# A change to a kernel

A Trainium2 kernel in Tile for eight cores. Each change is traced through the code before it is run; then its result is given, and at the end why.

## The inputs

From the reference program:

~~~python
kernel_name = 'mk_metaformer_d1_conv_nchw768_r4_2f63f2'
_drawn_inputs = setup_float32
def setup_float32(seed: int=0):
    np.random.seed(seed)
    _w = jnp.asarray
    def _rec_inputs():
        import jax
        import jax.numpy as jnp
        _gk = jax.random.key(0)
        x = -0.0002221 + 1 * jax.random.normal(jax.random.fold_in(_gk, 1), (8, 192, 16, 16), jnp.float32)
        return x
    x = _rec_inputs()
    def _L0_conv_setup():
        import jax, jax.numpy as jnp
        import numpy as np
        K = 7
        PAD = K // 2
        EPS = 1e-12
        def _offsets():
            offs = []
            offs += [(i, i) for i in range(K)]
            offs += [(i, K // 2) for i in range(K)]
            offs += [(i, K - 1 - i) for i in range(K)]
            offs += [(K // 2, i) for i in range(K)]
            return offs
        key = jax.random.key(0)
        k1, k2, k3 = jax.random.split(key, 3)
        B, C, H, W = (8, 192, 16, 16)
        OUT_C = 192
        feature = jax.random.normal(k1, (B, C, H, W), dtype=jnp.float32)
        conv_w = jax.random.normal(k2, (OUT_C, C + 4 * K), dtype=jnp.float32) * 0.02
        conv_b = jax.random.normal(k3, (OUT_C,), dtype=jnp.float32) * 0.02
        return {'feature': feature, 'conv_w': conv_w, 'conv_b': conv_b}
    _L0_conv_all = _L0_conv_setup()
    _L0_conv_in = {k: v for k, v in _L0_conv_all.items() if k in ('conv_w', 'conv_b')}
    del _L0_conv_all
    def _L0_ffn_setup():
        import jax, jax.numpy as jnp
        import numpy as np
        E = 8
        TOP_K = 2
        CAP_RATIO = 1.2
        key = jax.random.key(0)
        k1, k2, k3, k4 = jax.random.split(key, 4)
        B, L, D, H = (2, 512, 192, 512)
        x = jax.random.normal(k1, (B, L, D), dtype=jnp.float32)
        Wg = jax.random.normal(k2, (D, E), dtype=jnp.float32) * 0.02
        W1 = jax.random.normal(k3, (E, D, 2 * H), dtype=jnp.float32) * 0.02
        W2 = jax.random.normal(k4, (E, H, D), dtype=jnp.float32) * 0.02
        return {'x': x, 'Wg': Wg, 'W1': W1, 'W2': W2}
    _L0_ffn_all = _L0_ffn_setup()
    _L0_ffn_in = {k: v for k, v in _L0_ffn_all.items() if k in ('Wg', 'W1', 'W2')}
    del _L0_ffn_all
    return {'x': x, 'L0_conv_conv_w': _L0_conv_in['conv_w'], 'L0_conv_conv_b': _L0_conv_in['conv_b'], 'L0_ffn_Wg': _L0_ffn_in['Wg'], 'L0_ffn_W1': _L0_ffn_in['W1'], 'L0_ffn_W2': _L0_ffn_in['W2']}
def setup_float32(seed=0):
    import zlib
    import numpy as np
    out = dict(_drawn_inputs(seed))
    spreads = {}
    factors = {'L0_conv_conv_b': 2.894, 'L0_ffn_Wg': 5.361, 'L0_ffn_W1': 4.639, 'L0_ffn_W2': 4.642}
    for name, (base, spread) in spreads.items():
        noise = np.random.default_rng([zlib.crc32(name.encode()), seed]).standard_normal(out[name].shape)
        drawn = base * np.exp(spread * noise) if base else spread * noise
        out[name] = jnp.asarray(drawn.astype(out[name].dtype))
    for name, factor in factors.items():
        out[name] = (out[name] * factor).astype(out[name].dtype)
    return out
def setup_inputs():
    return {k: jnp.asarray(v).astype(jnp.bfloat16) for k, v in setup_float32(0).items()}
~~~

## The kernel

This version passes the check below.

~~~python
import numpy as np
import concourse.bass as bass
from concourse import mybir
from concourse.libnrt import PhysicalAddress, get_dma_mask_from_physical, logical_to_physical_core_id
F32 = mybir.dt.float32
BF16 = mybir.dt.bfloat16
U32 = mybir.dt.uint32
ALU = mybir.AluOpType
ACTF = mybir.ActivationFunctionType
POOL = mybir.EngineType.Pool
SP = mybir.EngineType.SP
ORDERED = {mybir.EngineType.PE, mybir.EngineType.DVE, mybir.EngineType.Activation, POOL}
B, C, HW = 8, 192, 256
E, H = 8, 512
CAP = 307
PAD = 52
S = 96
ND = 2
GROUPS = [list(range(8))]
def input_shard_spec():
    return {"x": (("core_a", "core_b", "hbm"), None, None, None)}
def offsets():
    K = 7
    o = [(i, i) for i in range(K)] + [(i, 3) for i in range(K)]
    o += [(i, K - 1 - i) for i in range(K)] + [(3, i) for i in range(K)]
    return [(r - 3, c - 3) for r, c in o]
def valid_table():
    t = np.zeros((128, 2, 28), np.float32)
    for blk in range(2):
        for p in range(128):
            h, w = divmod(blk * 128 + p, 16)
            for k, (dr, dc) in enumerate(offsets()):
                t[p, blk, k] = 0 <= h + dr < 16 and 0 <= w + dc < 16
    return t.reshape(128, 56)
def kernel(tc, ins, outs):
    nc = tc.nc
    x, out = ins["x"], outs[0]
    cw_d, cb_d = ins["L0_conv_conv_w"], ins["L0_conv_conv_b"]
    wg_d, w1_d, w2_d = ins["L0_ffn_Wg"], ins["L0_ffn_W1"], ins["L0_ffn_W2"]
    vt_d = nc.inline_tensor(valid_table(), name="valid_tab")
    with (
        tc.sbuf_pool(name="c", bufs=1) as cp,
        tc.sbuf_pool(name="wk", bufs=3) as wk,
        tc.psum_pool(name="ps", bufs=1) as ps,
        tc.manual_schedule(engines=ORDERED),
    ):
        def bank(i, shape, dtype, name):
            return ps.tile(shape, dtype, name=name, tag=f"b{i}")
        xc = cp.tile([96, 2, 256], BF16, name="xc")
        nc.sync.dma_start(xc[:], x[0].rearrange("(j p) h w -> p j (h w)", p=96))
        cw = cp.tile([96, 2, 220], BF16, name="cw")
        nc.scalar.dma_start(cw[:], cw_d.rearrange("(j p) c -> p j c", p=96))
        wcT = cp.tile([29, 192], BF16, name="wcT")
        nc.sync.dma_start(wcT[28:29, :], cb_d.rearrange("(a c) -> a c", a=1))
        vt = cp.tile([128, 2, 28], F32, name="vt")
        nc.sync.dma_start(vt[:], vt_d[:, :].rearrange("p (b k) -> p b k", b=2))
        w1, w2 = [], []
        def load_expert(e):
            a = cp.tile([128, 3, 512], BF16, name=f"w1_{e}")
            for hlf in range(2):
                nc.sync.dma_start(a[64 * hlf:64 * hlf + 64],
                                  w1_d[e, :, 512 * hlf:512 * hlf + 512].rearrange("(j p) f -> p j f", p=64))
            b = cp.tile([128, 4, 192], BF16, name=f"w2_{e}")
            nc.sync.dma_start(b[:], w2_d[e].rearrange("(p b) d -> p b d", b=4))
            w1.append(a)
            w2.append(b)
        wg = cp.tile([128, 2, 8], BF16, name="wg")
        load_expert(0)
        for e in range(1, E):
            load_expert(e)
            if e == 1:
                nc.sync.dma_start(wg[:, 0, :], wg_d[0:128, :])
                nc.sync.dma_start(wg[0:64, 1, :], wg_d[128:192, :])
        spin = cp.tile([1, 1], F32, name="spin")
        nc.vector.memset(spin[:], 0.0)
        nc.scalar.activation(spin[:], spin[:], ACTF.Silu)
        shift = cp.tile([128, 384], BF16, name="shift")
        nc.vector.memset(shift[:], 1.0)
        nc.gpsimd.affine_select(shift[:], shift[:], [[-1, 384]], ALU.is_equal, 0.0, base=128, channel_multiplier=1)
        ident = shift[:, 128:256]
        prods = cp.tile([96, 13, 2, PAD + 256], BF16, name="prods")
        nc.vector.memset(prods[:, :, :, 0:PAD], 0.0)
        neg1 = cp.tile([96, 96], BF16, name="neg1")
        nc.vector.memset(neg1[:], -1.0)
        cen = cp.tile([96, 96], BF16, name="cen")
        nc.vector.tensor_scalar(cen[:], ident[:96, :96], 192.0, -1.0, op0=ALU.mult, op1=ALU.add)
        ones = cp.tile([128, 256], BF16, name="ones")
        nc.vector.memset(ones[:], 1.0)
        mh = cp.tile([128, 4], F32, name="mh")
        nc.vector.memset(mh[:], -0.5)
        corrT = [cp.tile([29, 128], BF16, name=f"corrT{b}") for b in range(2)]
        for b in range(2):
            nc.vector.memset(corrT[b][:], 1.0)
        nc.gpsimd.memset(prods[:, :, :, PAD + 204:PAD + 256], 0.0)
        lo = cp.tile([128, 2, 256], BF16, name="lo")
        nc.gpsimd.memset(lo[:, :, 192:256], 0.0)
        iota8 = cp.tile([128, 8], F32, name="iota8")
        nc.gpsimd.iota(iota8[:], [[1, 8]], base=0, channel_multiplier=0, allow_small_or_imprecise_dtypes=True)
        def spin_pe(n, i):
            idle = bank(i, [128, 256], F32, "idle")
            for _ in range(n):
                nc.tensor.matmul(idle[:], ones[:, 0:128], ones[:], start=True, stop=True)
        cps = [bank(i, [96, 256], F32, f"cps{i}") for i in range(2)]
        for j in range(2):
            for i in range(2):
                nc.tensor.matmul(cps[j][:], (cen if i == j else neg1)[:], xc[:, i, :], start=(i == 0), stop=(i == 1))
        cc_ = cp.tile([96, 2, 256], BF16, name="cc_")
        nc.scalar.mul(cc_[:, 0, :], cps[0][:], 1.0 / 192)
        nc.vector.tensor_scalar(cc_[:, 1, :], cps[1][:], 1.0 / 192, None, op0=ALU.mult)
        for j in range(2):
            nc.scalar.activation(prods[:, 12, j, PAD:PAD + 256], cps[j][:], ACTF.Square, scale=1.0 / 192)
        WT = cp.tile([96, 2, 192], BF16, name="WT")
        wps = bank(3, [96, 2, 192], BF16, "wps")
        for oj in range(2):
            for j in range(2):
                nc.tensor.transpose(wps[:, j, 96 * oj:96 * oj + 96], cw[:, oj, 96 * j:96 * j + 96], ident[:96, :96])
        nc.scalar.copy(WT[:], wps[:])
        wcps = bank(4, [28, 192], BF16, "wcps")
        for oj in range(2):
            nc.tensor.transpose(wcps[:, 96 * oj:96 * oj + 96], cw[:, oj, 192:220], ident[:96, :96])
        X = [bank(i, [128, 192], F32, f"X{i}") for i in (2, 6)]
        for blk in range(2):
            for j in range(2):
                nc.tensor.matmul(X[blk][:, 96 * j:96 * j + 96], xc[:, j, 128 * blk:128 * blk + 128], ident[:96, :96],
                                 start=(j == 0), stop=True, skip_group_check=True)
        R0 = bank(5, [128, 4], F32, "R0")
        def window(k, n0, j):
            return prods[:, k, j, PAD + n0:PAD + n0 + 128]
        for blk in range(2):
            for j in range(2):
                nc.tensor.matmul(R0[:, 2 + blk:3 + blk], xc[:, j, 128 * blk:128 * blk + 128], ones[:96, 0:1],
                                 start=(j == 0), stop=(j == 1))
        for blk in range(2):
            for j in range(2):
                nc.tensor.matmul(R0[:, blk:blk + 1], window(12, 128 * blk, j), ones[:96, 0:1],
                                 start=(j == 0), stop=(j == 1))
        offs = offsets()
        flat = [dr * 16 + dc for dr, dc in offs]
        half = [(o, s) for o, s in enumerate(flat) if s > 0]
        index = {dd: o for o, dd in enumerate(offs)}
        pooled = [2, 5]
        def product(k):
            o, s = half[k]
            eng = nc.gpsimd if k in pooled else nc.vector
            eng.tensor_tensor(prods[:, k, :, PAD:PAD + 256 - s], cc_[:, :, 0:256 - s], cc_[:, :, s:256], ALU.mult)
        corr = [bank(1, [128, 28], F32, "corr0"), bank(5, [128, 28], F32, "corr1")]
        def product_sums(k, blk):
            o, s = half[k]
            neg = index[(-offs[o][0], -offs[o][1])]
            for col, n0 in ((o, 128 * blk), (neg, 128 * blk - s)):
                for j in range(2):
                    nc.tensor.matmul(corr[blk][:, col:col + 1], window(k, n0, j), ones[:96, 0:1],
                                     start=(j == 0), stop=(j == 1))
        def centre_sums(blk):
            for j in range(2):
                nc.tensor.matmul(corr[blk][:, 3:28:7], window(12, 128 * blk, j), ones[:96, 0:4],
                                 start=(j == 0), stop=(j == 1))
        order = [k for k in range(12) if k not in pooled]
        product(pooled[0])
        for k in order[:4]:
            product(k)
        pw = cp.tile([128, 2, 2], F32, name="pw")
        rq = cp.tile([128, 2, 2], F32, name="rq")
        nc.vector.tensor_scalar(pw[:, 0, :], R0[:, 0:2], 1.0 / 192, 1e-6, op0=ALU.mult, op1=ALU.add)
        nc.vector.tensor_copy(pw[:, 1, :], R0[:, 0:2])
        nc.gpsimd.tensor_tensor(rq[:].rearrange("p a b -> p (a b)"), pw[:].rearrange("p a b -> p (a b)"), mh[:],
                                ALU.pow)
        nm = cp.tile([128, 2], F32, name="nm")
        nc.vector.tensor_scalar(nm[:], R0[:, 2:4], -1.0 / 192, None, op0=ALU.mult)
        product(pooled[1])
        for k in order[4:8]:
            product(k)
        r = rq[:, 0, :]
        q = cp.tile([128, 2, 1], F32, name="q")
        qb = cp.tile([128, 2], BF16, name="qb")
        nrm = cp.tile([128, 2], F32, name="nrm")
        qv = cp.tile([128, 2, 28], F32, name="qv")
        nc.vector.scalar_tensor_tensor(q[:, :, 0], r, 1e12, rq[:, 1, :], ALU.mult, ALU.min)
        nc.vector.tensor_tensor(nrm[:], r, nm[:], ALU.mult)
        nc.vector.tensor_copy(qb[:], q[:, :, 0])
        product(order[8])
        nc.vector.tensor_tensor(qv[:], vt[:], q[:].to_broadcast([128, 2, 28]), ALU.mult)
        product(order[9])
        wsp = bank(3, [128, 192], F32, "wsp")
        for j in range(2):
            nc.tensor.matmul(wsp[:], ones[:96, 0:128], WT[:, j, :], start=(j == 0), stop=(j == 1))
        WX = bank(0, [128, 2, 192], F32, "WX")
        for blk in range(2):
            for j in range(2):
                nc.tensor.matmul(WX[:, blk, :], xc[:, j, 128 * blk:128 * blk + 128], WT[:, j, :],
                                 start=(j == 0), stop=(j == 1))
        centre_sums(0)
        for k in order[:5] + pooled[:1]:
            product_sums(k, 0)
        centre_sums(1)
        for k in order[:3]:
            product_sums(k, 1)
        ws = cp.tile([128, 192], F32, name="ws")
        nc.scalar.copy(ws[:], wsp[:])
        nc.scalar.copy(wcT[0:28, :], wcps[:])
        rwx = [cp.tile([128, 192], F32, name=f"rwx{b}") for b in range(2)]
        rws = [cp.tile([128, 192], F32, name=f"rws{b}") for b in range(2)]
        for blk in range(2):
            nc.scalar.mul(rwx[blk][:], WX[:, blk, :], rq[:, 0, blk:blk + 1])
            nc.scalar.mul(rws[blk][:], ws[:], nrm[:, blk:blk + 1])
            nc.gpsimd.tensor_tensor(rwx[blk][:], rwx[blk][:], rws[blk][:], ALU.add)
        for k in order[5:8]:
            product_sums(k, 0)
        qh = cp.tile([128, 2, 28], F32, name="qh")
        def shifted_q(blk, i):
            qs = bank(i, [128, 28], F32, "qs")
            for o, s in enumerate(flat):
                cross = s > 0 if blk == 0 else s < 0
                near = 128 + s
                far = s if blk == 0 else 256 + s
                nc.tensor.matmul(qs[:, o:o + 1], shift[:, near:near + 128], qb[:, blk:blk + 1], start=True,
                                 stop=not cross, skip_group_check=True)
                if cross:
                    nc.tensor.matmul(qs[:, o:o + 1], shift[:, far:far + 128], qb[:, 1 - blk:2 - blk], start=False,
                                     stop=True, skip_group_check=True)
            nc.vector.tensor_tensor(qh[:, blk, :], qs[:], qv[:, blk, :], ALU.mult)
        shifted_q(0, 7)
        for k in order[8:] + pooled[1:]:
            product_sums(k, 0)
        acc = cp.tile([128, 2, 192], F32, name="acc")
        st = cp.tile([128, 2, 6], F32, name="st")
        mv = cp.tile([128, 2, 2], F32, name="mv")
        r2 = [cp.tile([128, 1], F32, name=f"r2{b}") for b in range(2)]
        nmr = cp.tile([128, 2, 1], F32, name="nmr")
        xln = cp.tile([128, 2, 192], F32, name="xln")
        hh = [cp.tile([128, 256], BF16, name=f"hh{b}") for b in range(2)]
        xT = cp.tile([128, 3, 256], BF16, name="xT")
        lT = cp.tile([128, 2, 256], BF16, name="lT")
        corrm = [cp.tile([128, 28], BF16, name=f"corrm{b}") for b in range(2)]
        def corr_scale(blk):
            nc.vector.tensor_tensor(corrm[blk][:], corr[blk][:], qh[:, blk, :], ALU.mult)
        def corr_turn(blk):
            cT = bank(4 - blk, [28, 128], BF16, "cT")
            nc.tensor.transpose(cT[:], corrm[blk][:], ident)
            nc.scalar.copy(corrT[blk][0:28, :], cT[:])
        def corr_conv(blk):
            nc.tensor.matmul(X[blk][:], corrT[blk][:], wcT[:], start=False, stop=True, skip_group_check=True)
        def y_sum(blk):
            nc.vector.tensor_tensor(acc[:, blk, :], X[blk][:], rwx[blk][:], ALU.add)
        def y_stats(blk):
            nc.vector.bn_stats(st[:, blk, :], acc[:, blk, :])
            y_var(blk)
        def y_var(blk):
            nc.vector.bn_aggr(mv[:, blk, :], st[:, blk, :])
            nc.vector.tensor_scalar(r2[blk][:], mv[:, blk, 1:2], 1e-5, None, op0=ALU.add)
            nc.gpsimd.tensor_tensor(r2[blk][:], r2[blk][:], mh[:, 0:1], ALU.pow)
        def normalize(blk):
            for cols, src in ((slice(0, 192), slice(0, 192)), (slice(192, 256), slice(0, 64))):
                nc.vector.tensor_scalar(hh[blk][:, cols], acc[:, blk, src], mv[:, blk, 0:1], r2[blk][:],
                                        op0=ALU.subtract, op1=ALU.mult)
        def to_channels(blk, i):
            xTp = bank(i, [128, 3, 128], BF16, "xTp")
            for j in range(3):
                nc.tensor.transpose(xTp[:, j, :], hh[blk][:, 64 * j:64 * j + 128], ident)
            nc.vector.tensor_copy(xT[:, :, 128 * blk:128 * blk + 128], xTp[:])
        def low_parts(blk):
            nc.vector.scalar_tensor_tensor(nmr[:, blk, :], mv[:, blk, 0:1], -1.0, r2[blk][:], ALU.mult, ALU.mult)
            nc.scalar.activation(xln[:, blk, :], acc[:, blk, :], ACTF.Identity, bias=nmr[:, blk, :],
                                 scale=r2[blk][:])
            nc.gpsimd.tensor_tensor(lo[:, blk, 0:192], xln[:, blk, :], hh[blk][:, 0:192], ALU.subtract)
        def low_to_channels(blk):
            lTp = bank(5 + blk, [128, 2, 128], BF16, "lTp")
            for j in range(2):
                nc.tensor.transpose(lTp[:, j, :], lo[:, blk, 128 * j:128 * j + 128], ident)
            nc.scalar.copy(lT[:, :, 128 * blk:128 * blk + 128], lTp[:])
        nc.gpsimd.memset(wg[64:128, 1, :], 0.0)
        below = cp.tile([8, 8], BF16, name="below")
        nc.gpsimd.memset(below[:], 2.0)
        nc.gpsimd.affine_select(below[:], below[:], [[1, 8]], ALU.is_gt, 0.0, base=0, channel_multiplier=-1)
        tri = cp.tile([128, 128], BF16, name="tri")
        nc.gpsimd.memset(tri[:], 2.0)
        nc.gpsimd.affine_select(tri[:], tri[:], [[1, 128]], ALU.is_ge, 0.0, base=0, channel_multiplier=-1)
        nc.gpsimd.affine_select(tri[:], tri[:], [[1, 128]], ALU.not_equal, 1.0, base=0, channel_multiplier=-1)
        twos = cp.tile([128, 128], BF16, name="twos")
        nc.gpsimd.memset(twos[:], 2.0)
        slots = cp.tile([128, S], BF16, name="slots")
        nc.gpsimd.iota(slots[:], [[2, S]], base=1, channel_multiplier=0, allow_small_or_imprecise_dtypes=True)
        pid = nc.gpsimd.partition_id()
        lower = cp.tile([8, 1, 128], BF16, name="lower")
        nc.gpsimd.tensor_copy(lower[:], below[:, bass.ds(pid, 1)].unsqueeze(2).to_broadcast([8, 1, 128]))
        lgs = cp.tile([128, 2, 8], F32, name="lgs")
        mx = cp.tile([128, 2, 8], F32, name="mx")
        mi = cp.tile([128, 2, 8], U32, name="mi")
        mif = cp.tile([128, 2, 2, 1], F32, name="mif")
        oh = cp.tile([128, 4, 8], BF16, name="oh")
        ohv = oh[:].rearrange("p (b k) e -> p b (k e)", b=2)
        mine = cp.tile([1, 16], BF16, name="mine")
        every = cp.tile([8, 16], BF16, name="every")
        ohw = cp.tile([128, 4, 8], F32, name="ohw")
        wt = cp.tile([128, 2, 8], F32, name="wt")
        def logits():
            lg = bank(7, [128, 2, 8], F32, "lg")
            for blk in range(2):
                cols = slice(128 * blk, 128 * blk + 128)
                for j in range(2):
                    nc.tensor.matmul(lg[:, blk, :], xT[:, 2 * j, cols], wg[:, j, :], start=(j == 0), stop=False)
                for j in range(2):
                    nc.tensor.matmul(lg[:, blk, :], lT[:, j, cols], wg[:, j, :], start=False, stop=(j == 1))
            return lg
        def route(lg):
            nc.vector.tensor_copy(lgs[:], lg[:])
            for blk in range(2):
                nc.vector.max(mx[:, blk, :], lgs[:, blk, :])
            for blk in range(2):
                nc.vector.max_index(mi[:, blk, :], mx[:, blk, :], lgs[:, blk, :])
            nc.vector.tensor_copy(mif[:].rearrange("p b k o -> p b (k o)"), mi[:, :, 0:2])
            nc.vector.tensor_tensor(oh[:], iota8[:].unsqueeze(1).to_broadcast([128, 4, 8]),
                                    mif[:].rearrange("p b k o -> p (b k) o").to_broadcast([128, 4, 8]), ALU.is_equal)
        def counts():
            cntp = bank(7, [1, 16], F32, "cntp")
            for blk in range(2):
                nc.tensor.matmul(cntp[:], ones[:, 0:1], ohv[:, blk, :], start=(blk == 0), stop=(blk == 1))
            nc.scalar.copy(mine[:], cntp[:])
            with tc.collective(replica_groups=GROUPS, shared_outs=[every[:]], sems=1, stream="cnt") as cc:
                (recv,) = cc.sems
                inc = cc.remote_dma_broadcast_einops(every[:], mine[:], remote_sem=recv, repeat="R p f -> S (R p) f")
                cc.wait_inc(recv, inc, acquire=[every[:]])
        def route_weights():
            dd = cp.tile([128, 2, 1], F32, name="dd")
            nc.gpsimd.tensor_tensor(dd[:], mx[:, :, 0:1], mx[:, :, 1:2], ALU.subtract)
            th = cp.tile([128, 2, 1], F32, name="th")
            nc.scalar.activation(th[:], dd[:], ACTF.Tanh, scale=0.5)
            w12 = cp.tile([128, 2, 2, 1], F32, name="w12")
            nc.gpsimd.tensor_scalar(w12[:, :, 0, :], th[:], 0.5, 0.5, op0=ALU.mult, op1=ALU.add)
            nc.gpsimd.tensor_scalar(w12[:, :, 1, :], th[:], -0.5, 0.5, op0=ALU.mult, op1=ALU.add)
            nc.gpsimd.tensor_tensor(ohw[:], oh[:], w12[:].rearrange("p b k o -> p (b k) o").to_broadcast([128, 4, 8]),
                                    ALU.mult)
        rank = cp.tile([128, 2, 16], F32, name="rank")
        ranks = cp.tile([128, 2, 8], F32, name="ranks")
        wtb = cp.tile([128, 2, 8], BF16, name="wtb")
        flag = cp.tile([1, 1], U32, name="flag")
        def rank_tokens():
            rk = bank(7, [128, 2, 16], F32, "rk")
            for blk in range(2):
                nc.tensor.matmul(rk[:, blk, :], tri[:], ohv[:, blk, :], start=True, stop=(blk == 0))
                if blk:
                    nc.tensor.matmul(rk[:, blk, :], twos[:], ohv[:, 0, :], start=False, stop=True)
            nc.vector.tensor_copy(rank[:], rk[:])
            nc.vector.tensor_tensor(ranks[:], rank[:, :, 0:8], rank[:, :, 8:16], ALU.add)
        def overflow_flag():
            n8 = cp.tile([1, 8], F32, name="n8")
            top = cp.tile([1, 8], F32, name="top")
            nc.vector.tensor_tensor(n8[:], mine[:, 0:8], mine[:, 8:16], ALU.add)
            nc.vector.max(top[:], n8[:])
            nc.vector.tensor_copy(flag[:], top[:, 0:1])
        def capacity():
            low = bank(7, [128, 16], F32, "low")
            nc.tensor.matmul(low[:], lower[:, 0, :], every[:], start=True, stop=True)
            pos = cp.tile([128, 2, 16], F32, name="pos")
            nc.vector.tensor_tensor(pos[:], rank[:], low[:].unsqueeze(1).to_broadcast([128, 2, 16]), ALU.add)
            kw = cp.tile([128, 2, 16], F32, name="kw")
            nc.vector.scalar_tensor_tensor(kw[:], pos[:], float(2 * CAP - 1),
                                           ohw[:].rearrange("p (b k) e -> p b (k e)", b=2), ALU.is_le, ALU.mult)
            nc.vector.tensor_tensor(wt[:], kw[:, :, 0:8], kw[:, :, 8:16], ALU.add)
            nc.vector.tensor_copy(wtb[:], wt[:])
        fin = cp.tile([128, 2, 192], BF16, name="fin")
        oT = cp.tile([96, 2, 256], BF16, name="oT")
        land = cp.tile([96, 8, 2, 256], BF16, name="land")
        acts, ups = {}, {}
        def up_mm(e, parts, rhs, n, banks):
            ups[e] = []
            for (h0, h1), (gi, ui) in zip(parts, banks):
                g = bank(gi, [128, h1 - h0, n], F32, "g")
                u = bank(ui, [128, h1 - h0, n], F32, "u")
                ups[e].append((h0, h1, g, u))
                for hb in range(h0, h1):
                    for j in range(3):
                        for hlf, dst in ((1, u), (0, g)):
                            pp = slice(64 * hlf, 64 * hlf + 64)
                            nc.tensor.matmul(dst[:, hb - h0, :], w1[e % E][pp, (j + hlf) % 3, hb:512:4], rhs(pp, j),
                                             start=(j == 0), stop=(j == 2), tile_position=(64 * hlf, 0))
            acts[e] = wk.tile([128, 4, n], BF16, name="act", tag=f"act{n}", bufs=4)
        def silu(e):
            for i, (h0, h1, g, u) in enumerate(ups[e]):
                n = u.shape[2]
                sg = wk.tile([128, h1 - h0, n], BF16, name="sg", tag=f"sg{n}", bufs=4)
                nc.scalar.activation(sg[:], u[:], ACTF.Silu)
                ups[e][i] = (h0, h1, g, sg)
        def mult(e):
            for h0, h1, g, sg in ups.pop(e):
                nc.vector.tensor_tensor(acts[e][:, h0:h1, :], g[:], sg[:], ALU.mult)
        def up_all(d, gi, ui):
            cols = slice(128 * (d // E), 128 * (d // E) + 128)
            up_mm(d, [(0, 4)], lambda pp, j: xT[pp, j, cols], 128, [(gi, ui)])
        def down_all(d, y):
            for hb in range(4):
                nc.tensor.matmul(y, acts[d][:, hb, :], w2[d % E][:, hb, :], start=(hb == 0), stop=(hb == 3))
        pick = [cp.tile([128, 2, S], BF16, name=f"pick{e}") for e in range(E)]
        xg, put, outp = {}, {}, []
        def pick_slots(e):
            for blk in range(2):
                nc.vector.tensor_scalar(pick[e][:, blk, :], slots[:], ranks[:, blk, e:e + 1], None, op0=ALU.is_equal)
        def gather(e):
            xp = bank(2, [128, 3, S], F32, "xp")
            for j in range(3):
                for blk in range(2):
                    nc.tensor.matmul(xp[:, j, :], hh[blk][:, 64 * j:64 * j + 128], pick[e][:, blk, :],
                                     start=(blk == 0), stop=(blk == 1))
            pp = bank(7, [S, 2, 128], BF16, "pp")
            for blk in range(2):
                nc.tensor.transpose(pp[:, blk, :], pick[e][:, blk, :], ident)
            xg[e] = wk.tile([128, 3, S], BF16, name="xg", tag="xg", bufs=3)
            nc.vector.tensor_copy(xg[e][:], xp[:])
            put[e] = wk.tile([S, 2, 128], BF16, name="put", tag="put", bufs=4)
            nc.scalar.copy(put[e][:], pp[:])
        def up(e, parts=1):
            i = e % 2
            if parts == 1:
                up_mm(e, [(0, 4)], lambda pp, j: xg[e][pp, j, :], S, [(i, 3 + i)])
            else:
                up_mm(e, [(0, 2), (2, 4)], lambda pp, j: xg[e][pp, j, :], S, [(i, 3 + i), (1 - i, 4 - i)])
        yps, yss = {}, {}
        def down(e, half=None):
            d0, d1 = (0, 192) if half is None else (96 * half, 96 * half + 96)
            if not half:
                yss[e] = wk.tile([S, 192], BF16, name="ys", tag="ys", bufs=3)
                ws = wk.tile([S, 1], F32, name="ws", tag="ws", bufs=3)
                yps[e] = ws
            y = bank(5, [S, 256], F32, "y")
            if not half:
                for blk in range(2):
                    nc.tensor.matmul(y[:, 200:201], pick[e][:, blk, :], wtb[:, blk, e:e + 1],
                                     start=(blk == 0), stop=(blk == 1))
            for hb in range(4):
                nc.tensor.matmul(y[:, 0:d1 - d0], acts[e][:, hb, :], w2[e][:, hb, d0:d1],
                                 start=(hb == 0), stop=(hb == 3))
            if not half:
                nc.scalar.copy(yps[e][:], y[:, 200:201])
            nc.scalar.mul(yss[e][:, d0:d1], y[:, 0:d1 - d0], yps[e][:])
        def scatter(e, half=None):
            d = slice(0, 192) if half is None else slice(96 * half, 96 * half + 96)
            if not outp:
                outp.append(bank(6, [128, 2, 192], F32, "outp"))
            for blk in range(2):
                nc.tensor.matmul(outp[0][:, blk, d], put[e][:, blk, :], yss[e][:, d],
                                 start=(e == ND and blk == 0), stop=(e == E - 1), skip_group_check=True)
        ov = out.rearrange("b (j p) h w -> p b j (h w)", p=96)
        def finish(j, i):
            d = slice(96 * j, 96 * j + 96)
            nc.vector.tensor_tensor(fin[:, :, d], outp[0][:, :, d], acc[:, :, d], ALU.add)
            oTp = bank(i, [96, 2, 128], BF16, "oTp")
            for blk in range(2):
                nc.tensor.transpose(oTp[:, blk, :], fin[:, blk, d], ident)
            nc.scalar.copy(oT[:, j, :], oTp[:].rearrange("p b n -> p (b n)"))
        def give():
            with tc.collective(replica_groups=GROUPS, shared_outs=[land[:]], sems=2, stream="out") as cc:
                for arm in tc.SwitchCoreId([POOL, SP], n=128):
                    rank_ = arm.logical % 8
                    root = logical_to_physical_core_id(arm.logical - rank_, arm.node_id_4)
                    pa = PhysicalAddress.from_phys(root, node_id=arm.node_id_4)
                    mask = get_dma_mask_from_physical(arm.pa.phys, root)
                    if rank_:
                        for j in range(2):
                            cc.remote_dma(land[:, rank_, j, :], oT[:, j, :], remote_sem=cc.sems[j], pid=pa.pnc,
                                          routing_id=pa.rid, dma_engine_mask=mask)
                    else:
                        cc.wait_entry_barrier(synchronizes=[land[:]])
                        n = sum(get_dma_mask_from_physical(
                            logical_to_physical_core_id(arm.logical + k, arm.node_id_4), root).bit_count()
                            for k in range(1, 8))
                        for j in range(2):
                            nc.sync.dma_start(ov[:, 0, j, :], oT[:, j, :])
                            cc.wait_inc(cc.sems[j], n, acquire=[land[:, :, j, :]])
                            nc.sync.dma_start(ov[:, 1:8, j, :], land[:, 1:8, j, :])
        corr_scale(0)
        for k in order[3:6] + pooled[:1]:
            product_sums(k, 1)
        corr_turn(0)
        shifted_q(1, 3)
        corr_conv(0)
        y_sum(0)
        for k in order[6:] + pooled[1:]:
            product_sums(k, 1)
        corr_scale(1)
        spin_pe(2, 7)
        y_stats(0)
        corr_turn(1)
        spin_pe(2, 7)
        corr_conv(1)
        spin_pe(3, 7)
        normalize(0)
        y_sum(1)
        nc.vector.bn_stats(st[:, 1, :], acc[:, 1, :])
        to_channels(0, 7)
        spin_pe(3, 4)
        y_var(1)
        low_parts(0)
        up_all(0, 0, 3)
        silu(0)
        normalize(1)
        to_channels(1, 7)
        low_to_channels(0)
        up_all(1, 1, 4)
        low_parts(1)
        mult(0)
        silu(1)
        up_all(8, 2, 3)
        mult(1)
        low_to_channels(1)
        silu(8)
        lg = logits()
        up_all(9, 0, 4)
        route(lg)
        mult(8)
        silu(9)
        counts()
        rank_tokens()
        route_weights()
        mult(9)
        pick_slots(2)
        pick_slots(3)
        yd = cp.tile([128, 4, 192], F32, name="yd")
        for i, d in enumerate((0, 1, 8, 9)):
            y = bank(5 + i % 2, [128, 192], F32, "yd")
            down_all(d, y[:])
            nc.scalar.copy(yd[:, i, :], y[:])
        gather(2)
        gather(3)
        pick_slots(4)
        up(2)
        silu(2)
        mult(2)
        gather(4)
        pick_slots(5)
        up(3)
        silu(3)
        overflow_flag()
        capacity()
        mult(3)
        tmp = cp.tile([128, 192], F32, name="tmp")
        for i, d in enumerate((0, 1, 8, 9)):
            nc.gpsimd.tensor_scalar(tmp[:], yd[:, i, :], wt[:, d // E, d % E:d % E + 1], None, op0=ALU.mult)
            nc.gpsimd.tensor_tensor(acc[:, d // E, :], acc[:, d // E, :], tmp[:], ALU.add)
        for e in range(4, E - 1):
            down(e - 2)
            if e + 1 < E:
                gather(e + 1)
            if e > 4:
                scatter(e - 3)
            if e + 2 < E:
                pick_slots(e + 2)
            up(e)
            silu(e)
            mult(e)
        more = nc.values_load(flag[0:1, 0:1], engines=[mybir.EngineType.PE, mybir.EngineType.DVE,
                                                       mybir.EngineType.Activation], min_val=0, max_val=256)
        down(E - 3)
        scatter(E - 4)
        up(E - 1, parts=2)
        with tc.If(more > S):
            wo = cp.tile([128, 2, 8], F32, name="wo")
            nc.vector.scalar_tensor_tensor(wo[:], ranks[:], float(2 * S), wt[:], ALU.is_gt, ALU.mult)
            for blk in range(2):
                for e in range(ND, E):
                    pass
        silu(E - 1)
        mult(E - 1)
        down(E - 2)
        scatter(E - 3)
        down(E - 1, 0)
        down(E - 1, 1)
        scatter(E - 2)
        scatter(E - 1, 0)
        finish(0, 3)
        scatter(E - 1, 1)
        finish(1, 4)
        give()
~~~

## The check

Each version is built for the chip and then run in the instruction-level simulator with its race detector on. The run must end, and the outputs must be finite and agree with the reference within bounds. A version can fail by a data race, a semaphore race, a deadlock, NaN or inf, wrong values, a read of memory that it has not written, or a refusal by the build. The simulator fills memory that was never written with NaN and refuses most reads of bytes that still belong to an earlier tile. Tile gives a tile its slot at its first write; tiles of one tag take their slots in the order in which the code first writes them, while other ready work may be reordered; a deadlock over slots is found when the kernel is built. The race detector takes semaphore waits and drains, with what follows from them, as order. Queue order serves between TensorE's matmuls and transposes, except in the row-tile case below; on another engine it does not order a compute instruction's write after an earlier compute instruction's read, whatever the distance. It also counts as data races, when nothing orders them, two engines on one PSUM bank and 32-partition quadrant, reads included; two matmuls from different row tiles of one tiling mode into one bank and quadrant; and two Pool instructions in which different Q7 cores both read or both write the same 16 partitions, the cores being counted from each operand's start partition. A wait on an engine's compute instruction covers its earlier compute instructions. Most reads of SBUF or PSUM bytes last written under another tensor's name are refused, padding included.

## Change 1, to the kernel above

~~~diff
--- before.py
+++ after.py
@@ -10,11 +10,12 @@
 POOL = mybir.EngineType.Pool
 SP = mybir.EngineType.SP
 ORDERED = {mybir.EngineType.PE, mybir.EngineType.DVE, mybir.EngineType.Activation, POOL}
+BRANCH = {mybir.EngineType.PE, mybir.EngineType.DVE, mybir.EngineType.Activation}
 B, C, HW = 8, 192, 256
 E, H = 8, 512
 CAP = 307
 PAD = 52
-S = 96
+S = 64
 ND = 2
 GROUPS = [list(range(8))]
 def input_shard_spec():
@@ -250,6 +251,7 @@
             nc.vector.tensor_scalar(r2[blk][:], mv[:, blk, 1:2], 1e-5, None, op0=ALU.add)
             nc.gpsimd.tensor_tensor(r2[blk][:], r2[blk][:], mh[:, 0:1], ALU.pow)
         def normalize(blk):
+            nc.vector.scalar_tensor_tensor(nmr[:, blk, :], mv[:, blk, 0:1], -1.0, r2[blk][:], ALU.mult, ALU.mult)
             for cols, src in ((slice(0, 192), slice(0, 192)), (slice(192, 256), slice(0, 64))):
                 nc.vector.tensor_scalar(hh[blk][:, cols], acc[:, blk, src], mv[:, blk, 0:1], r2[blk][:],
                                         op0=ALU.subtract, op1=ALU.mult)
@@ -259,7 +261,6 @@
                 nc.tensor.transpose(xTp[:, j, :], hh[blk][:, 64 * j:64 * j + 128], ident)
             nc.vector.tensor_copy(xT[:, :, 128 * blk:128 * blk + 128], xTp[:])
         def low_parts(blk):
-            nc.vector.scalar_tensor_tensor(nmr[:, blk, :], mv[:, blk, 0:1], -1.0, r2[blk][:], ALU.mult, ALU.mult)
             nc.scalar.activation(xln[:, blk, :], acc[:, blk, :], ACTF.Identity, bias=nmr[:, blk, :],
                                  scale=r2[blk][:])
             nc.gpsimd.tensor_tensor(lo[:, blk, 0:192], xln[:, blk, :], hh[blk][:, 0:192], ALU.subtract)
@@ -358,7 +359,6 @@
                                            ohw[:].rearrange("p (b k) e -> p b (k e)", b=2), ALU.is_le, ALU.mult)
             nc.vector.tensor_tensor(wt[:], kw[:, :, 0:8], kw[:, :, 8:16], ALU.add)
             nc.vector.tensor_copy(wtb[:], wt[:])
-        fin = cp.tile([128, 2, 192], BF16, name="fin")
         oT = cp.tile([96, 2, 256], BF16, name="oT")
         land = cp.tile([96, 8, 2, 256], BF16, name="land")
         acts, ups = {}, {}
@@ -385,7 +385,7 @@
             for h0, h1, g, sg in ups.pop(e):
                 nc.vector.tensor_tensor(acts[e][:, h0:h1, :], g[:], sg[:], ALU.mult)
         def up_all(d, gi, ui):
-            cols = slice(128 * (d // E), 128 * (d // E) + 128)
+            cols = slice(128 * (d // E % 2), 128 * (d // E % 2) + 128)
             up_mm(d, [(0, 4)], lambda pp, j: xT[pp, j, cols], 128, [(gi, ui)])
         def down_all(d, y):
             for hb in range(4):
@@ -404,9 +404,9 @@
             pp = bank(7, [S, 2, 128], BF16, "pp")
             for blk in range(2):
                 nc.tensor.transpose(pp[:, blk, :], pick[e][:, blk, :], ident)
-            xg[e] = wk.tile([128, 3, S], BF16, name="xg", tag="xg", bufs=3)
+            xg[e] = wk.tile([128, 3, S], BF16, name="xg", tag="xg", bufs=4)
             nc.vector.tensor_copy(xg[e][:], xp[:])
-            put[e] = wk.tile([S, 2, 128], BF16, name="put", tag="put", bufs=4)
+            put[e] = wk.tile([S, 2, 128], BF16, name="put", tag="put", bufs=6)
             nc.scalar.copy(put[e][:], pp[:])
         def up(e, parts=1):
             i = e % 2
@@ -414,39 +414,35 @@
                 up_mm(e, [(0, 4)], lambda pp, j: xg[e][pp, j, :], S, [(i, 3 + i)])
             else:
                 up_mm(e, [(0, 2), (2, 4)], lambda pp, j: xg[e][pp, j, :], S, [(i, 3 + i), (1 - i, 4 - i)])
-        yps, yss = {}, {}
-        def down(e, half=None):
-            d0, d1 = (0, 192) if half is None else (96 * half, 96 * half + 96)
-            if not half:
-                yss[e] = wk.tile([S, 192], BF16, name="ys", tag="ys", bufs=3)
-                ws = wk.tile([S, 1], F32, name="ws", tag="ws", bufs=3)
-                yps[e] = ws
-            y = bank(5, [S, 256], F32, "y")
-            if not half:
+        yss = {}
+        def down(e, i=5):
+            y = bank(i, [S, 256], F32, "y")
+            for hb in range(4):
+                nc.tensor.matmul(y[:, 0:192], acts[e][:, hb, :], w2[e][:, hb, :], start=(hb == 0), stop=(hb == 3))
+            yss[e] = wk.tile([S, 192], BF16, name="ys", tag="ys", bufs=4)
+            nc.scalar.mul(yss[e][:], y[:, 0:192], wslot[:, e:e + 1])
+        wslot = cp.tile([S, E], F32, name="wslot")
+        def slot_weights(e0, e1):
+            wp = bank(7, [S, E], F32, "wp")
+            for e in range(e0, e1):
                 for blk in range(2):
-                    nc.tensor.matmul(y[:, 200:201], pick[e][:, blk, :], wtb[:, blk, e:e + 1],
+                    nc.tensor.matmul(wp[:, e:e + 1], pick[e][:, blk, :], wtb[:, blk, e:e + 1],
                                      start=(blk == 0), stop=(blk == 1))
-            for hb in range(4):
-                nc.tensor.matmul(y[:, 0:d1 - d0], acts[e][:, hb, :], w2[e][:, hb, d0:d1],
-                                 start=(hb == 0), stop=(hb == 3))
-            if not half:
-                nc.scalar.copy(yps[e][:], y[:, 200:201])
-            nc.scalar.mul(yss[e][:, d0:d1], y[:, 0:d1 - d0], yps[e][:])
-        def scatter(e, half=None):
-            d = slice(0, 192) if half is None else slice(96 * half, 96 * half + 96)
+            nc.scalar.copy(wslot[:, e0:e1], wp[:, e0:e1])
+        def scatter(e):
             if not outp:
-                outp.append(bank(6, [128, 2, 192], F32, "outp"))
-            for blk in range(2):
-                nc.tensor.matmul(outp[0][:, blk, d], put[e][:, blk, :], yss[e][:, d],
-                                 start=(e == ND and blk == 0), stop=(e == E - 1), skip_group_check=True)
+                outp.append(bank(6, [96, 2, 256], F32, "outp"))
+            for j in range(2):
+                nc.tensor.matmul(outp[0][:, j, :], yss[e][:, 96 * j:96 * j + 96],
+                                 put[e][:].rearrange("s b n -> s (b n)"), start=(e == ND and j == 0),
+                                 stop=(e == E - 1), skip_group_check=True)
+        accb = cp.tile([128, 2, 192], BF16, name="accb")
+        def scatter_acc():
+            for j in range(2):
+                for blk in range(2):
+                    nc.tensor.matmul(outp[0][:, j, 128 * blk:128 * blk + 128], accb[:, blk, 96 * j:96 * j + 96], ident,
+                                     start=False, stop=False, skip_group_check=True)
         ov = out.rearrange("b (j p) h w -> p b j (h w)", p=96)
-        def finish(j, i):
-            d = slice(96 * j, 96 * j + 96)
-            nc.vector.tensor_tensor(fin[:, :, d], outp[0][:, :, d], acc[:, :, d], ALU.add)
-            oTp = bank(i, [96, 2, 128], BF16, "oTp")
-            for blk in range(2):
-                nc.tensor.transpose(oTp[:, blk, :], fin[:, blk, d], ident)
-            nc.scalar.copy(oT[:, j, :], oTp[:].rearrange("p b n -> p (b n)"))
         def give():
             with tc.collective(replica_groups=GROUPS, shared_outs=[land[:]], sems=2, stream="out") as cc:
                 for arm in tc.SwitchCoreId([POOL, SP], n=128):
@@ -490,83 +486,97 @@
         spin_pe(3, 4)
         y_var(1)
         low_parts(0)
+        dense = [e + E * blk for blk in range(2) for e in range(ND)]
         up_all(0, 0, 3)
+        normalize(1)
+        low_parts(1)
         silu(0)
-        normalize(1)
         to_channels(1, 7)
         low_to_channels(0)
         up_all(1, 1, 4)
-        low_parts(1)
         mult(0)
+        low_to_channels(1)
         silu(1)
         up_all(8, 2, 3)
+        lg = logits()
+        route(lg)
+        up_all(9, 0, 4)
+        silu(8)
         mult(1)
-        low_to_channels(1)
-        silu(8)
-        lg = logits()
-        up_all(9, 0, 4)
-        route(lg)
-        mult(8)
-        silu(9)
         counts()
         rank_tokens()
+        silu(9)
+        pick_slots(2)
+        mult(8)
         route_weights()
+        yd = cp.tile([128, 4, 192], F32, name="yd")
+        def dense_down(i):
+            y = bank(5 + i % 2, [128, 192], F32, "yd")
+            down_all(dense[i], y[:])
+            nc.scalar.copy(yd[:, i, :], y[:])
+        dense_down(0)
+        dense_down(1)
+        gather(2)
         mult(9)
-        pick_slots(2)
         pick_slots(3)
-        yd = cp.tile([128, 4, 192], F32, name="yd")
-        for i, d in enumerate((0, 1, 8, 9)):
-            y = bank(5 + i % 2, [128, 192], F32, "yd")
-            down_all(d, y[:])
-            nc.scalar.copy(yd[:, i, :], y[:])
-        gather(2)
+        dense_down(2)
+        dense_down(3)
         gather(3)
         pick_slots(4)
         up(2)
         silu(2)
+        gather(4)
         mult(2)
-        gather(4)
+        capacity()
         pick_slots(5)
         up(3)
         silu(3)
-        overflow_flag()
-        capacity()
         mult(3)
         tmp = cp.tile([128, 192], F32, name="tmp")
-        for i, d in enumerate((0, 1, 8, 9)):
+        for i, d in enumerate(dense):
             nc.gpsimd.tensor_scalar(tmp[:], yd[:, i, :], wt[:, d // E, d % E:d % E + 1], None, op0=ALU.mult)
             nc.gpsimd.tensor_tensor(acc[:, d // E, :], acc[:, d // E, :], tmp[:], ALU.add)
         for e in range(4, E - 1):
+            if e == 4:
+                slot_weights(2, 5)
             down(e - 2)
-            if e + 1 < E:
-                gather(e + 1)
+            gather(e + 1)
+            slot_weights(e + 1, e + 2)
             if e > 4:
                 scatter(e - 3)
             if e + 2 < E:
                 pick_slots(e + 2)
+            if e == 5:
+                overflow_flag()
             up(e)
             silu(e)
             mult(e)
-        more = nc.values_load(flag[0:1, 0:1], engines=[mybir.EngineType.PE, mybir.EngineType.DVE,
-                                                       mybir.EngineType.Activation], min_val=0, max_val=256)
+        more = nc.values_load(flag[0:1, 0:1], engines=sorted(BRANCH, key=str), min_val=0, max_val=256)
         down(E - 3)
         scatter(E - 4)
         up(E - 1, parts=2)
+        down(E - 2)
+        scatter(E - 3)
+        silu(E - 1)
+        mult(E - 1)
         with tc.If(more > S):
             wo = cp.tile([128, 2, 8], F32, name="wo")
             nc.vector.scalar_tensor_tensor(wo[:], ranks[:], float(2 * S), wt[:], ALU.is_gt, ALU.mult)
             for blk in range(2):
                 for e in range(ND, E):
-                    pass
-        silu(E - 1)
-        mult(E - 1)
-        down(E - 2)
-        scatter(E - 3)
-        down(E - 1, 0)
-        down(E - 1, 1)
+                    d = 2 * E + E * blk + e
+                    up_all(d, 0, 3)
+                    silu(d)
+                    mult(d)
+                    y = bank(2, [128, 192], F32, "yo")
+                    down_all(d, y[:])
+                    nc.vector.scalar_tensor_tensor(acc[:, blk, :], y[:], wo[:, blk, e:e + 1], acc[:, blk, :],
+                                                   ALU.mult, ALU.add)
+        nc.scalar.copy(accb[:], acc[:])
+        down(E - 1, 2)
+        scatter_acc()
         scatter(E - 2)
-        scatter(E - 1, 0)
-        finish(0, 3)
-        scatter(E - 1, 1)
-        finish(1, 4)
+        scatter(E - 1)
+        nc.scalar.copy(oT[:, 0, :], outp[0][:, 0, :])
+        nc.vector.tensor_copy(oT[:, 1, :], outp[0][:, 1, :])
         give()
~~~

### Trace

1. Hunks in diff order.
- `BRANCH` names three engines, and `S` goes from 96 to 64. This shapes `slots`, `pick`, `xg`, `put`, `ys`, `act64`, `sg64`.
- The `nmr` write moves from `low_parts` to `normalize`.
- `fin` goes; `up_all` takes `d // E % 2`.
- `xg` gets 4 slots, `put` 6, `ys` 4.
- `down` takes a bank and drops its weight column. `slot_weights` writes bank 7 and `wslot`.
- `outp` becomes [96, 2, 256] on bank 6, `accb` and `scatter_acc` are new, `finish` goes.
- The main schedule is reordered: low parts, logits, route, dense downs, gathers, capacity, flag.
- The `If` body now does real work on banks 0, 3, 2. The tail copies `outp` on two engines.

2. Does S=64 still route correctly? `tri` is 2 above the diagonal and 1 on it, so a token holding e has rank 2·before+1, and any other token an even rank. `slots` is 1, 3, ..., 127, all exact in BF16. Slot 63 is rank 127; the 65th token has 129. In the branch `ranks > 128` times `wt` keeps exactly tokens 65 and up, since `wt` is 0 for tokens without e. Nothing is counted twice or lost. The mean load is 256·2/8 = 64, so the maximum count almost surely exceeds 64 and the branch runs.

3. Is `nmr` written before ACT reads it? `normalize(0)` precedes `low_parts(0)`, and `normalize(1)` now precedes the earlier `low_parts(1)`. The inputs `mv` and `r2` come from `y_var`, called before each. The slices per blk are disjoint.

4. Can the reordered queues wait in a circle?
- PE: up0, to_channels(1), low_to_channels(0), up1, low_to_channels(1), up8, logits, up9, counts, ranks.
- ACT: low activations 0 and 1, silu(0), lT copies around the ups, silu(1), silu(8), `mine`, silu(9), Tanh.
- DVE: normalize(1), xT copy, mult(0), route, mult(1), ranks, pick 2, mult(8), `xg` of 2, mult(9).
- up8 needs bank 3 from silu(0) and bank 2 from `y_sum(0)`. up9 needs bank 0 from mult(0), ahead of `route` on DVE, and bank 4 from silu(1). Logits need both `lT` halves, now ahead of them. `route` needs logits, ahead of up9.
- gather(2) needs bank 2 from mult(8), which precedes its `xg` copy. dense_down(3) needs mult(9), which waits for nothing later.
- up(2) takes banks 0 and 3 (mult(9), silu(8)); up(3) takes 1 and 4 (mult(1), silu(9)).

Every wait points backwards.

5. Bank 7 runs lg, cntp, rk, pp(2), pp(3), pp(4), low, wp, pp(5), wp and so on. Each is read by DVE or ACT before the next is written, in the same program order. `capacity` needs `every`, whose sends depend only on `counts`, and `ohw` from `route_weights`, called earlier. The cross-core wait is therefore met.

6. `slot_weights(2, 5)` at e=4 uses pick 2 to 4 and `wtb`, both written by then. It copies only columns 2:5, the ones it wrote. Each column's pair of matmuls closes before the next `start`; clearing bits leaves finished data. Column 5 follows at e=4, 6 at e=5, 7 at e=6. `down(2)` reads column 2 and the last `down(7)` reads column 7, each written before. `wslot` is a [64, 1] F32 scale, legal for ScalarE. Tile adds the same-engine wait.

7. Slots. `put` has six slots for experts 2 to 7, so none is reused. `xg[6]` reuses `xg[2]` after up(2). `ys` has four: 2, 3, 4, 5; `ys[6]` in down(6) takes the slot freed by scatter(2), at e=5. `ys[7]` takes the slot of 3, whose scatter ran at e=6. No cycle.

8. `outp` is 2·256·4 = 2048 bytes, exactly bank 6, previously the dense y of index 3, read by ACT. scatter(2): j=0 has `start=True`, clearing the whole bank over 96 partitions (three quadrants). j=1 has `start=False` and finds clear bits, so it overwrites. As the Trainium skill's PSUM page states, one `first_mm` in a bank with later disjoint columns is sound. Later scatters and `scatter_acc` accumulate. Shapes: lhsT [64, 96], rhs [64, 256]; and `accb` [128, 96] by `ident` [128, 128], giving acc transposed at token columns 128·blk. That matches `oT[p, j, n]`.

9. Do mixed heights collide in bank 6? Scatters use rows 0 to 63 only, one row tile; `scatter_acc` uses all 128 rows. The fault named in the check is different row tiles of one mode. The scatters share one tile, and the full-height matmul belongs to another mode, so queue order serves.

10. The branch: d = 16 + 8·blk + e. First d=18: `18 // 8 % 2` = 0, expert 2. Middle d=23: blk 0, expert 7. Last d=31: blk 1, expert 7. `w1[d % E]`, `w2[d % E]` and the xT columns agree. g and u fill banks 0 and 3, 2048 bytes each, with row tile 0 only in g and 64 only in u. Were these banks free? up(7) used 1, 4 and 0, 3; silu(7) and mult(7) now stand before the `If`. Bank 2's last holder was gather(7), copied out earlier. `act128` has four slots, freed by the dense downs. Engines inside are PE, ACT, DVE, all in `BRANCH`, all loaded with `more`. No Pool instruction appears. The accumulate reads y from PSUM and acc from SBUF: one PSUM tensor input, legal.

11. `flag` is written at e=5, before `values_load`, from `mine`, which nothing overwrites. Counts to 256 are exact.

12. After the `If`, `accb` copies `acc`, last written by Pool or by the branch's DVE; Tile tracks both. The BF16 rounding there is about the size of the output's own. `down(7, 2)` takes bank 2 after `yo`.

13. Do the last copies race? `nc.scalar.copy(oT[:, 0, :], outp[0][:, 0, :])` and the DVE copy of half 1 read the same bank and quadrants, which counts as a conflict even for reads. Both go through one tile, `outp[0]`, and Tile serializes any same-bank pair of two engines within a tensor. Closed by that tracking. `oT` halves are both written before `give()`.

14. Space: `fin` is replaced by an equal `accb`, while pick, act64 and sg64 shrink. `put` grows by two slots of 512 bytes.

15. Weighing: no step ended in a fault. The riskiest new access is the pair of reads of bank 6 by ACT and DVE, closed by both being accesses to the one tile `outp[0]`. Next comes the large conditional body, whose banks are freed by moving `silu(E - 1)` and `mult(E - 1)` ahead of `with tc.If(more > S):`. The forecast is a pass, with some doubt left for the builder's handling of the branch.

Verdict before the run: it passes the check (chance of passing: 84 in 100).

### Result

The version passed the check.

## Why change 1 passed

A near version deadlocked:

~~~text
concourse.bass_interp.DeadlockException: Deadlock detected!
Tile wp_967 (needed by I-968, InstMatmult from kernel.py::429) is waiting for a slot of tag 'b7' of pool 'ps' (bufs=1); all of that tag's slots are held by pp_960.
Tile put_965 (needed by I-966, InstTensorCopy from kernel.py::410) is waiting for a slot of tag 'put' (without tag= or offset=, a tile's tag is its name) of pool 'wk' (bufs=4); all of that tag's slots are held by put_755, put_784, put_829, put_908.
If the tiles on a line above must be live at the same time, raise bufs= for their tag or give some of them another tag.
[cut]
~~~

From that version to this one:

~~~diff
--- before.py
+++ after.py
@@ -405,7 +405,7 @@
             for blk in range(2):
                 nc.tensor.transpose(pp[:, blk, :], pick[e][:, blk, :], ident)
-            xg[e] = wk.tile([128, 3, S], BF16, name="xg", tag="xg", bufs=3)
+            xg[e] = wk.tile([128, 3, S], BF16, name="xg", tag="xg", bufs=4)
             nc.vector.tensor_copy(xg[e][:], xp[:])
-            put[e] = wk.tile([S, 2, 128], BF16, name="put", tag="put", bufs=4)
+            put[e] = wk.tile([S, 2, 128], BF16, name="put", tag="put", bufs=6)
             nc.scalar.copy(put[e][:], pp[:])
         def up(e, parts=1):
@@ -420,5 +420,5 @@
             for hb in range(4):
                 nc.tensor.matmul(y[:, 0:192], acts[e][:, hb, :], w2[e][:, hb, :], start=(hb == 0), stop=(hb == 3))
-            yss[e] = wk.tile([S, 192], BF16, name="ys", tag="ys", bufs=3)
+            yss[e] = wk.tile([S, 192], BF16, name="ys", tag="ys", bufs=4)
             nc.scalar.mul(yss[e][:], y[:, 0:192], wslot[:, e:e + 1])
         wslot = cp.tile([S, E], F32, name="wslot")
~~~

The weakest place is `gather(e + 1)` followed by `slot_weights(e + 1, e + 2)` and only then `scatter(e - 3)`. All three touch TensorE, whose order is manual. At e=5, `gather(6)` transposes into `pp` on bank 7, and ScalarE copies it into `put[6]`.

In the near version `put` has four slots, held by experts 2 to 5; the message lists `put_755, put_784, put_829, put_908`. `put[6]`, the fifth `put` tile and so `put_965`, needs the slot that only `scatter(2)` frees. `scatter(2)` sits behind `slot_weights(6, 7)`, whose `wp_967` needs bank 7, and `pp_960` keeps bank 7 until the copy into `put_965` runs. That closes the circle, so the build gives no program.

Here `tag="put", bufs=6` gives each of experts 2 to 7 its own slot. The copy waits for no scatter, `pp` is released, `wp` gets the bank, and TensorE reaches `scatter(2)`.

The original kernel also had `put` with `bufs=4` and gathered before scattering. It had no `slot_weights` between them, so `scatter(2)` could free the slot before `gather(7)` asked for bank 7.

The message shows the two waits and which tiles hold the slots. That a slot is released only after its tile's last reader is Tile's rule, and the link through `scatter(2)` is read from the code. Whether `bufs=5`, or the old `xg` and `ys` counts, would also build is not run.

On a chip. No chip run of this version is shown, and a pass in the simulator leaves that open.

The trace in hindsight. The forecast was right, and step 7 decided it: "`put` has six slots for experts 2 to 7, so none is reused". The recount gives six gathers, experts 2 to 7.

Step 5 listed bank 7's tiles and said each is read before the next is written, but did not ask what the ScalarE copy out of `pp` itself waits for. That link between `put` slots and bank 7 was the real risk; step 7's count closes it without naming it.

The build and run settle the doubt left about the conditional body, as far as the simulator goes, and the two reads of `outp[0]` from step 13.

To carry over. When, on an engine whose order is manual, a new user of a single-slot PSUM bank is placed between a gather and the scatter that frees the gather's SBUF slots, follow the evacuating copy: if its destination tag has no free slot until that later scatter, the bank and the slot wait on each other.
